# A change to a kernel

A Trainium2 kernel in raw Bass. Each change is traced through the code before it is run; then its result is given, and at the end why.

## The kernel

This version passes the check below. Parts that the changes do not touch are left out, as marked.

~~~python
import concourse.bass as bass
from concourse import mybir
from contextlib import ExitStack
F32 = mybir.dt.float32
F32R = mybir.dt.float32r
U32 = mybir.dt.uint32
ALU = mybir.AluOpType
ACT = mybir.ActivationFunctionType
AX = mybir.AxisListType
P = 128
D = 512
KC = D // P
DK = 32
HG = P // DK
NG = D // P
SQ = 224
QH = SQ // 2
SK = 750
KT = 6
KW = SK // KT
SKP = (KT - 1) * KW + P + 1
KSPLIT = (0, 376, SK)
# ... lines 23 to 25 left out
F = 1408
# ... lines 27 to 33 stand in the diff
TIE_DOWN = 1.0 - 2.0 ** -22
ROUND = 1.5 * 2.0 ** 22
QSTEPS = 9
def reached(engine, sem, count):
# ... lines 38 to 43 stand in the diff
        "shift": 9.92,
        "pv": (11.15, 13.92, 13.92),
# ... lines 46 to 139 left out
    at = PLACES[g % NG]
    return [(place, (kind, g, p)) for kind, places in (("pv", "pv"),) for p, place in enumerate(at[places])]
def slot_units(g, first, last):
    at = PLACES[g]
    placed = [(float(i), ("score", g, i // 4, i % 4)) for i in range(12)]
    def add(where, *units):
        places = where if isinstance(where, tuple) else (where,)
        placed.extend(zip(places, units))
# ... lines 148 to 164 left out
    for m, slot in enumerate(FFN_SLOTS):
# ... lines 166 to 175 left out
    if g == 1 and not last:
        add(at["norm"], ("norm", 1, 0), ("norm", 1, 1))
        add(at["norm2"], ("norm2", 1, 0), ("norm2", 1, 1))
    if g == 2 and not last:
# ... lines 180 to 185 stand in the diff
    if g < 2 or not last:
        add(at["k"], ("k", g + 2, 0), ("k", g + 2, 1))
        add(at["k_lo"], ("k_lo", g + 2, 0), ("k_lo", g + 2, 1))
        add(at["q"], ("q", g + 2))
        add(at["q_lo"], ("q_lo", g + 2))
        add(at["q"] + 0.05, ("mask_q", g + 2))
# ... lines 192 to 197 stand in the diff
    units = [("load_x", 0), ("load_w", 0), ("load_ctx", 0), ("load_w", 1), ("load_w", 2), ("load_w", 3)]
    units += [("ffn_load", 0), ("norm", 0, 0), ("norm", 0, 1), ("norm2", 0, 0), ("norm2", 0, 1)]
# ... lines 200 to 204 left out
    v = [("v", 0, 0, n) for n in range(KT)]
    units += m[0:2] + [("k", 1, 0)] + m[2:4] + [("k", 1, 1)] + m[4:5] + [("k_lo", 1, 0)] + m[5:6]
# ... lines 207 to 238 stand in the diff
    probs = [probs_whole[0:KW, p, :, :, :] for p in range(3)]
    in_values = values_whole[:, :, :, :].rearrange("p a b c -> p (a b c)")
    in_probs = probs_whole[:, :, :, :, :].rearrange("p a b c d -> p (a b c d)")
    w_raw = [idle[:, n * KC * D:(n + 1) * KC * D].rearrange("p (c d) -> p c d", c=KC)
# ... lines 243 to 250 stand in the diff
    fw_power = sb("fw_power", [P, share])
    fw_scales = [sb(f"fw_{n}", [P, share // BLK]) for n in ("amax", "scale", "inv_scale")]
    stats = sb("stats", [QH, 2, 6])
# ... lines 254 to 259 stand in the diff
    shift_rows = [q[:, :, :].rearrange("p h q -> p (h q)").rearrange("p (m c) -> p m c", c=P) for q in qstack]
# ... lines 261 to 265 left out
    made = {n: sem(f"{n}_made") for n in names}
    exp_done = sem("exp_done")
    hi_done = {n: sem(f"{n}_hi_done") for n in ("k", "q", "xt", "ctx", "sum")}
    lo_done = {n: sem(f"{n}_lo_done") for n in ("k", "q", "xt", "ctx", "sum")}
# ... lines 270 to 277 left out
    pow_steps = sem("ln_pow_steps")
    xn_done = sem("xn_done")
    bias_added = sem("res_bias_added")
    x1_done = sem("x1_done")
# ... lines 282 to 288 stand in the diff
    head_mask_made = sem("head_mask_made")
    masked = sem("q_masked")
    fw_loaded = [sem(f"fw_share_loaded{i}") for i in range(2)]
# ... lines 292 to 296 left out
    ident_made = sem("ident_made")
# ... lines 298 to 304 stand in the diff
        if kind == "v":
            return ((b + unit[1]) * 2 + unit[2]) * KT + unit[3]
        per = {"score": 12, "max": 2 * MT, "shift": 1, "k": 2, "q": 1, "pv": 3, "sum": 1}
        if kind in per:
# ... lines 309 to 311 left out
    def count(b, *unit):
        return index_of(unit, b) + 1
    def stack_count(b, t):
        return (b * (NG // 2) + t // 2 + 1) * 16 * STACK_DMAS
    def low_count(b, t):
# ... lines 317 to 322 stand in the diff
    def phases(engine, body):
        body(0, start_units(), [None, None], [None] * 3)
        v_end = [("v", 0, 0, KT - 2), ("v", 0, 0, KT - 1)]
        m_end = [("max", 0, 2 * MT - 2), ("max", 0, 2 * MT - 1), ("shift", 0, 0)]
# ... lines 327 to 335 stand in the diff
        def body(b, units, proj_last, max_last):
# ... lines 337 to 343 stand in the diff
                    proj_last[proj % 2] = u
# ... lines 345 to 425 left out
                elif kind == "pv":
# ... lines 427 to 432 left out
                    for k in range(2):
# ... lines 434 to 440 left out
                        for j in range(HG):
                            last = nc.tensor.matmul(pv_bank[j * DK:(j + 1) * DK, SQ:2 * SQ], ones[0:KW, :],
                                                    probs[p][:, j, k, :], start=False, stop=(kt == KT - 1),
                                                    skip_group_check=True)
# ... lines 445 to 450 stand in the diff
        pe.wait_ge(ones_stacked, 2)
        phases(pe, body)
    @block.scalar
# ... lines 454 to 463 stand in the diff
                    mx += 1
                if kind == "score":
                    p, j = u[2], u[3]
                    act.wait_ge(made["score"], count(b, *u))
# ... lines 468 to 501 left out
                elif kind == "heads_hi":
# ... lines 503 to 505 left out
                    nc.scalar.activation(o_part[0][:, t % NG, :], heads[:, :], ACT.Identity,
                                         bias=biases[:, 2, t % NG:t % NG + 1]).then_inc(hi_done["sum"], 1)
                elif kind == "split_w":
# ... lines 509 to 514 stand in the diff
        for par in range(2):
            nc.scalar.activation(kstack[par][SHIFT:STK, :, :], ones[SHIFT:STK, 0:HG].unsqueeze(2).to_broadcast(
                [MT, HG, SKP]), ACT.Copy).then_inc(ones_stacked, 1)
# ... lines 518 to 520 left out
    def _(dve):
        def body(b, units, proj_last, max_last):
            proj = mx = 0
# ... lines 524 to 530 stand in the diff
                    mbank = max_bank[mx % 3]
                    mx += 1
                if kind == "max":
                    m, kh = u[2] // 2, u[2] % 2
                    dve.wait_ge(made["max"], count(b, *u))
# ... lines 536 to 595 left out
                elif kind == "norm":
# ... lines 597 to 601 left out
                    nc.vector.bn_aggr(mean_var[:, u[2], :], stats[:, u[2], :]).then_inc(var_done, 1)
                elif kind == "ffn_quant":
                    chain = 3 * b + t
                    if u[2] == 1:
                        dve.wait_ge(fw_loaded[chain % 2], 16 * (chain // 2) + 16)
                    else:
# ... lines 608 to 613 stand in the diff
                    nc.vector.tensor_scalar(xn[:, u[2], :], xn[:, u[2], :], mean_var[:, u[2], 0:1],
                                            rstd[:, u[2]:u[2] + 1], ALU.subtract, ALU.mult).then_inc(xn_done, 1)
                elif kind == "out":
                    dve.wait_ge(made["out"], count(b, *u))
                    reached(dve, bias_added, 2 * (b + t) + u[2] + 1)
                    nc.vector.tensor_tensor(res[:, u[2], :], where[u][0:QH, :], res[:, u[2], :],
                                            ALU.add).then_inc(x1_done, 1)
# ... lines 621 to 637 left out
    def _(pool):
        def body(b, units, proj_last, max_last):
            for u in units:
                kind, t = u[0], u[1]
                if kind == "norm":
                    n = 2 * (b + t) + u[2]
                    pool.wait_ge(var_done, n + 1)
                    nc.gpsimd.tensor_tensor(rstd[:, u[2]:u[2] + 1], mean_var[:, u[2], 1:2], ln_consts[0:QH, 1:2],
                                            ALU.add).then_inc(pow_steps, 1)
# ... lines 647 to 652 stand in the diff
                    nc.gpsimd.tensor_tensor(q_masked[t % 2][:, :, :],
                                            q_part[t % 2][0][:, :].unsqueeze(1).to_broadcast([P, HG, SQ]),
                                            head_mask[:, :].unsqueeze(2).to_broadcast([P, HG, SQ]), ALU.mult)\
                        .then_inc(masked, 1)
                elif kind == "add_bias":
                    reached(pool, res_loaded, 16 * (b + t + 1))
                    for h in range(2):
                        nc.gpsimd.tensor_tensor(res[:, h, :], res[:, h, :], bo_rows[:, :], ALU.add)\
                            .then_inc(bias_added, 1)
        nc.gpsimd.memset(ident[:, :], 0.0).then_inc(ident_made, 1)
        for par in range(2):
            nc.gpsimd.memset(kstack[par][0:SHIFT, :, SK:SKP].bitcast(F32), 0.0).then_inc(pads_zeroed, 1)
        for part in ctx_part:
# ... lines 666 to 674 left out
    def _(sp):
        def share_of(weights, m, b):
            return weights[m].rearrange("r c -> (r c)").rearrange("(p b k) -> b p k", p=P, k=share)[
                bass.ds(b, 1), :, :].rearrange("b p k -> (b p) k")
        heads_of = [slice(j * DK, (j + 1) * DK) for j in range(HG)]
        def rows(tensor, b, h=None):
# ... lines 681 to 684 left out
        def body(b, units, proj_last, max_last):
            for u in units:
                kind, t = u[0], u[1]
                if kind == "load_w":
# ... lines 689 to 692 left out
                    if t == 0:
                        for n, src in enumerate((dram["bq"], dram["bk"], dram["bv"])):
                            sp.dma_start(biases[:, n, :], src).then_inc(small_loaded, 16)
                        sp.dma_start(bo_rows[:, :], dram["bo"].partition_broadcast(QH)).then_inc(small_loaded, 16)
# ... lines 697 to 709 stand in the diff
                        "b p c s -> (b p) c s")).then_inc(ctx_loaded, 16)
                elif kind == "load_x":
                    reached(sp, made["xt"], 2 * (b + t))
                    sp.dma_start(xn[:, :, :], rows(dram["x"], b + t)).then_inc(x_loaded, 16)
# ... lines 714 to 727 left out
                elif kind == "stack":
                    par = t % 2
                    for j in range(HG):
                        for r in range(2):
                            sp.dma_start(kstack[par][heads_of[r], j, 0:SK].bitcast(F32),
                                         k_part[par][0][heads_of[j], :].bitcast(F32)).then_inc(stacked[par], 16)
                        for r, qp in enumerate((0, 1, 0)):
# ... lines 735 to 743 stand in the diff
    amax, scale, inv = (s[:, 0:nb] for s in scales)
    power, t = (w[:, 0:width] for w in work)
    def blocks(ap):
        return ap.rearrange("p (n k) -> p n k", k=BLK)
    def spread(ap):
        return ap.unsqueeze(2).to_broadcast([P, nb, BLK])
    dve = nc.vector
    if n == 1:
        return dve.tensor_reduce(amax, blocks(x), AX.X, ALU.max, apply_absolute_value=True)
    if n == 2:
        return dve.tensor_scalar(scale, amax, 1.0 / 6.0, 1e-12, ALU.mult, ALU.max)
    if n == 3:
        return dve.reciprocal(inv, scale)
    if n == 4:
        return dve.scalar_tensor_tensor(blocks(a), blocks(x), TIE_DOWN, spread(inv), ALU.mult, ALU.mult)
    if n == 5:
        return dve.tensor_scalar(power.bitcast(U32), a.bitcast(U32), EXP_MASK, None, ALU.bitwise_and)
    if n == 6:
        return dve.tensor_scalar(power, power, 1.0, None, ALU.max)
    if n == 7:
        return dve.scalar_tensor_tensor(t, power, ROUND, a, ALU.mult, ALU.add)
# ... lines 765 to 835 stand in the diff
    def quant(*steps):
        return [("quant", n, s, has(-1), has(2)) for s in steps if has(-1) or has(2)]
    def when(k, *units):
        return list(units) if has(k) else []
    return [*when(3, ("load", n + 3)), *when(0, ("gate_up", n, 0)), *quant(1, 2),
            *when(-3, ("store", n - 3)), *quant(3, 4), *when(-1, ("load_res", n - 1)),
            *when(1, ("turn_x", n + 1)), *when(-2, ("turn_h", n - 2, 0, has(1))),
            *when(3, ("norm", n + 3)), *when(0, ("hidden", n, 0), ("gate_up", n, 1)),
            *quant(5), *when(1, ("turn_x_lo", n + 1)), *quant(6), *when(-2, ("turn_h_lo", n - 2, 0)),
            *when(-2, ("turn_h", n - 2, 1, has(1)), ("down", n - 2, 0), ("turn_h", n - 2, 2, has(1))),
            *quant(7), *when(0, ("hidden", n, 1)), *when(-2, ("turn_h_lo", n - 2, 1)),
            *when(3, ("normalize", n + 3)), *when(0, ("gate_up", n, 2)), *quant(8),
# ... lines 848 to 858 stand in the diff
        return ctx.enter_context(nc.psum_tensor(name, [P, 512], F32))
    def sem(name):
        return ctx.enter_context(nc.semaphore(name))
    W = F + D
    xn = [sb(f"f_xn{i}", [P, D]) for i in range(2)]
    hidden = sb("f_hidden", [P, W])
    scaled = sb("f_scaled", [P, W])
# ... lines 866 to 873 stand in the diff
    mean_var = sb("f_mean_var", [P, 2])
    rstd = sb("f_rstd", [P, 1])
    spacer = sb("f_spacer", [P, 1])
    gate_bank = [bank(f"gate_bank{i}") for i in range(2)]
# ... lines 878 to 893 stand in the diff
# ... lines 894 to 897 left out
# ... lines 898 to 905 stand in the diff
            body(tiles // 2 - 2, period_units(n, left=4 - n))
# ... lines 907 to 911 left out
    def by_chunk(ap):
        return ap.rearrange("p (m k) -> p m k", k=P)
# ... lines 914 to 919 stand in the diff
            for kind, n, *_rest in units:
                tile = 2 * i + n
                if kind == "load":
# ... lines 923 to 928 stand in the diff
                        .then_inc(res_loaded[n % 2], 16)
                elif kind == "store":
                    reached(sp, y_done, tile + 1)
                    sp.dma_start(ys[bass.ds(tile, 1), :, :].rearrange("a p d -> (a p) d"), res[n % 2][:, :])\
                        .then_inc(stored[n % 2], 16)
        phases(sp, body)
        for par in range(2):
            sp.wait_ge(stored[par], 16 * (tiles // 2))
    @block.tensor
    def _(pe):
        def body(i, units):
            for kind, n, *rest in units:
                tile = 2 * i + n
                if kind == "turn_x":
# ... lines 943 to 945 left out
                    for c in range(KC):
                        col = F + c * P
# ... lines 948 to 953 stand in the diff
                    par = (3 * n + c) % 2
# ... lines 955 to 965 left out
                elif kind == "turn_h":
# ... lines 967 to 976 left out
                    last.then_inc(h_turned, 1)
                elif kind == "down":
                    c = rest[0]
                    q = 3 * tile + c
# ... lines 981 to 986 stand in the diff
                                                    start=(m == 0 and k == 0), stop=(m == FC - 1 and k == 2))
                    last.then_inc(down_part, 1)
        phases(pe, body)
    @block.scalar
    def _(act):
        def body(i, units):
            for kind, n, *rest in units:
                tile = 2 * i + n
                if kind == "turn_x":
# ... lines 996 to 1001 stand in the diff
                    par = (3 * n + c) % 2
                    w = CH[c + 1] - CH[c]
                    act.wait_ge(gated, q + 1)
                    reached(act, hidden_done, q - 1)
                    nc.scalar.activation(act_gate[par][:, 0:w], gate_bank[par][:, 0:w],
                                         ACT.Silu).then_inc(silu_done, 1)
                elif kind == "turn_h":
                    c = rest[0]
                    q = 3 * tile + c
                    w = CH[c + 1] - CH[c]
                    act.wait_ge(h_turned, q + 1)
                    reached(act, down_part, q - 2)
                    nc.scalar.activation(hqt[0][:, CH[c] // P:CH[c + 1] // P, :],
                                         by_chunk(turn_bank[1 - c % 2][:, 0:w]), ACT.Copy).then_inc(h_hi, 1)
        phases(act, body)
    @block.gpsimd
    def _(pool):
        def body(i, units):
            for kind, n, *_rest in units:
                tile = 2 * i + n
                if kind == "norm":
                    pool.wait_ge(ln_steps, 2 * tile + 2)
                    nc.gpsimd.tensor_tensor(rstd[:, :], mean_var[:, 1:2], ln_consts[:, 1:2],
                                            ALU.add).then_inc(pow_steps, 1)
                    pool.wait_ge(pow_steps, 2 * tile + 1)
                    nc.gpsimd.tensor_tensor(rstd[:, :], rstd[:, :], ln_consts[:, 0:1],
                                            ALU.pow).then_inc(pow_steps, 1)
        phases(pool, body)
    @block.vector
    def _(dve):
        def body(i, units):
            for kind, n, *rest in units:
# ... lines 1034 to 1044 left out
                elif kind == "quant":
# ... lines 1046 to 1057 left out
                    cols = slice(0 if with_h else F, W if with_x else F)
# ... lines 1059 to 1064 stand in the diff
                                            xqt[n % 2][0][:, :, :].bitcast(F32), ALU.subtract).then_inc(x_lo, 1)
                elif kind == "hidden":
                    c = rest[0]
                    par = (3 * n + c) % 2
# ... lines 1069 to 1087 left out
def cross_attention_ffn(nc, dram, out):
    batches = dram["x"].shape[0]
    x1 = nc.dram_tensor("x1_scratch", (batches, SQ, D), F32, kind="Internal").ap()
    ffn_raw = [dram[n] for n in ("gate", "up", "down")]
    ffn_quant = [nc.dram_tensor(f"ffn_quant{n}", w.shape, F32, kind="Internal").ap() for n, w in enumerate(ffn_raw)]
    with ExitStack() as whole:
        def keep(name, shape, dt=F32):
            return whole.enter_context(nc.sbuf_tensor(name, shape, dt))
# ... lines 1096 to 1108 stand in the diff
    import concourse.bacc as bacc
    from concourse.bass_utils import run_bass_kernel_spmd
    nc = bacc.Bacc("TRN2", target_bir_lowering=False, num_devices=1, dynamic_dma_scratch_size=2048)
    batches = x.shape[0]
# ... lines 1113 to 1125 left out
    dram = {n: nc.dram_tensor(f"in_{n}", a.shape, mybir.dt.from_np(a.dtype), kind="ExternalInput").ap()
            for n, a in arrays.items()}
# ... lines 1128 to 1131 left out
~~~

## The check

Each version is built for the chip and then run in the instruction-level simulator with its race detector on. The run must end, and the outputs must be finite and agree with the reference within bounds. A version can fail by a data race, a semaphore race, a deadlock, NaN or inf, wrong values, a read of memory that it has not written, or a refusal by the build. The simulator fills memory that was never written with NaN and refuses most reads of bytes that still belong to an earlier tile.

## Change 1, to the kernel above

~~~diff
--- before.py
+++ after.py
@@ -27,7 +27,10 @@
 FC = F // P
 CH = (0, 512, 1024, F)
 BLK = 16
-WU = 2 * FC + FC
+RAWS = 3
+OPERANDS = 6 * KC * D + 2 * KC * SKP + 2 * KC * SQ
+EARLY = 2 * 2 * KC * P
+GATE_UP = [(n, i) for lo in (0, 4, 8) for n in (0, 1) for i in range(lo, min(lo + 4, FC))]
 EPS = 1e-5
 PASSES = ((0, 0), (0, 1), (1, 0))
 EXP_MASK = 0x7F800000
@@ -38,6 +41,7 @@
     if not isinstance(count, int) or count > 0:
         engine.wait_ge(sem, count)
 FFN_SLOTS = (0, 1, 3)
+PROJECTIONS = ("k", "q", "v", "xt", "out", "turn", "first_turn")
 PLACES = (
     {
         "max": (0.33, 0.37, 0.51, 1.8, 1.99, 2.05, 4.01, 4.64, 4.69, 6.6, 6.7, 7.57, 8.2, 8.79),
@@ -180,6 +184,9 @@
         add(at["ctx"], *[("ctx", 1, c) for c in range(KC)])
         add(at["xt"], ("xt", 1, 0), ("xt", 1, 1))
         add(at["xt_lo"], ("xt_lo", 1, 0), ("xt_lo", 1, 1))
+    if last:
+        for place, unit in LAST_UNITS[g]:
+            add(place, unit)
     if g == 3:
         add(at["load_res"], ("load_res", 0))
         add(at["add_bias"], ("add_bias", 0))
@@ -192,6 +199,22 @@
         ahead, half = g // 2, 1 - g // 2
         add(at["v"], *[("v", ahead, half, 3 * (g % 2) + n) for n in range(3)])
     return [unit for _, unit in sorted(placed, key=lambda item: item[0])]
+def last_units():
+    placed = [(0, 5.0, ("first_load", 0)), (0, 5.0, ("first_load", 1))]
+    placed += [(2, 0.45, ("turn_load", j)) for j in range(RAWS)]
+    for j in range(len(GATE_UP) - 1):
+        g, at = (2, 1.2 + 1.08 * j) if j < 10 else (3, 0.2 + 1.08 * (j - 10))
+        placed.append((g, at, ("turn", j)))
+        placed.append((g, at + 0.35, ("turn_hi", j)))
+        placed.append((g, at + 0.7, ("turn_lo", j)))
+        if j + RAWS < len(GATE_UP):
+            placed.append((g, at + 0.1, ("turn_load", j + RAWS)))
+    placed += [(2, 0.5 + 0.6 * i, ("first_norm", i)) for i in range(2)]
+    placed += [(2, 1.8 + 0.6 * i, ("first_norm2", i)) for i in range(2)]
+    placed += [(2, 3.2 + 0.9 * s, ("first_quant", 0, s + 1)) for s in range(QSTEPS)]
+    placed += [(3, 1.0, ("first_turn", 0)), (3, 1.3, ("first_turn_hi", 0)), (3, 1.9, ("first_turn_lo", 0))]
+    placed += [(3, 2.2 + 0.9 * s, ("first_quant", 1, s + 1)) for s in range(QSTEPS)]
+    return [[(at, unit) for slot, at, unit in placed if slot == g] for g in range(NG)]
 def batch_units(first, last):
     return [u for g in range(NG) for u in slot_units(g, first, last)]
 def start_units():
@@ -207,32 +230,41 @@
     units += [("q", 1), ("mask_q", 1), ("k_lo", 1, 1)] + m[6:8] + [("q_lo", 1), ("split_w", 3), ("need_w", 3)]
     units += v[0:1] + m[8:10] + v[1:2] + m[10:12] + v[2:3] + m[12:13] + v[3:4] + m[13:14]
     return units + v[4:6] + [("shift", 0, 0)]
+LAST_UNITS = last_units()
 END_UNITS = [unit for place, unit in sorted(attend_units(NG - 1), key=lambda item: item[0]) if place >= 12]
-END_UNITS += [("ffn_store", 2), ("inverse", 3, 0), ("inverse", 3, 1), ("heads", 3), ("heads_hi", 3), ("sum_lo", 3), ("out", 0, 0), ("out", 0, 1)]
+END_UNITS += [("turn", 21), ("turn_hi", 21), ("ffn_store", 2), ("first_turn", 1), ("inverse", 3, 0), ("inverse", 3, 1), ("heads", 3), ("heads_hi", 3), ("sum_lo", 3), ("first_turn_hi", 1), ("turn_lo", 21), ("first_turn_lo", 1), ("out", 0, 0), ("out", 0, 1)]
 END_UNITS += [("store_x1", 0, 0), ("store_x1", 0, 1)]
-def attention(nc, ctx, dram, ident, ln_consts, x1, ffn_raw, ffn_quant, batches):
+def attention(nc, ctx, dram, ident, ln_consts, x1, ffn_raw, ffn_quant, batches, region, ctx_raw, early, gate_up, xqt, fs):
     def sb(name, shape, dt=F32):
         return ctx.enter_context(nc.sbuf_tensor(name, shape, dt))
     def bank(name):
         return ctx.enter_context(nc.psum_tensor(name, [P, 512], F32))
     def sem(name):
         return ctx.enter_context(nc.semaphore(name))
-    w_hi_lo = [[sb(f"w{n}_{h}", [P, KC, D], F32R) for h in ("hi", "lo")] for n in ("k", "q", "v", "o")]
+    taken = [0, 0]
+    def take(whole, rows, cols):
+        n = 0 if whole is region else 1
+        at = taken[n]
+        taken[n] += rows * cols
+        flat = whole[:, at:at + rows * cols]
+        return flat if rows == 1 else flat.rearrange("p (r c) -> p r c", r=rows)
+    w_hi_lo = [[take(region, KC, D) for h in range(2)] for n in range(3)]
+    w_hi_lo.append([sb(f"wo_{h}", [P, KC, D], F32R) for h in ("hi", "lo")])
     W_K, W_Q, W_V, W_O = range(4)
     kstack = [sb(f"kstack{i}", [STK, HG, SKP], F32R) for i in range(2)]
-    ctx_hi = sb("ctx_hi", [P, KC, SKP], F32R)
-    ctx_lo = sb("ctx_lo", [P, KC, SKP], F32R)
+    ctx_hi = take(region, KC, SKP)
+    ctx_lo = take(region, KC, SKP)
     ones = sb("ones", [P, DK])
     head_mask = sb("head_mask", [P, HG])
     biases = sb("biases", [P, 3, KC])
     bo_rows = sb("bo_rows", [QH, D])
-    ctx_raw = sb("ctx_raw", [P, KC, SK])
+    xt_part = [take(region, KC, SQ) for h in range(2)]
     ctx_part = (ctx_hi, ctx_lo)
     qstack = [sb(f"qstack{i}", [STK, HG, SQ], F32R) for i in range(2)]
     k_low = sb("k_low", [P, SK], F32R)
-    k_part = [[sb(f"k_high{i}", [P, SK], F32R), k_low] for i in range(2)]
-    q_masked = [sb(f"q_masked{i}", [P, HG, SQ], F32R) for i in range(2)]
-    q_part = [[sb(f"q_part{i}{h}", [P, SQ], F32R) for h in range(2)] for i in range(2)]
+    k_part = [[take(early, 1, SK), k_low], [sb("k_high1", [P, SK], F32R), k_low]]
+    q_masked = [take(early, HG, SQ), sb("q_masked1", [P, HG, SQ], F32R)]
+    q_part = [[take(early, 1, SQ) for h in range(2)], [sb(f"q_part1{h}", [P, SQ], F32R) for h in range(2)]]
     values_whole = sb("values", [P, 2, KT, 256])
     values = values_whole[0:KW, :, :, :]
     probs_whole = sb("probs", [P, 3, HG, 2, SQ])
@@ -243,8 +275,8 @@
              for idle, n in ((in_values, 0), (in_probs, 0), (in_probs, 1), (in_values, 0))]
     heads = sb("heads", [P, SQ])
     o_part = [sb(f"o_part{h}", [P, NG, SQ], F32R) for h in range(2)]
-    xn = sb("xn", [QH, 2, D])
-    xt_part = [sb(f"xt_part{h}", [P, KC, SQ], F32R) for h in range(2)]
+    xn_whole = sb("xn", [P, 2, D])
+    xn = xn_whole[0:QH, :, :]
     res = sb("res", [QH, 2, D])
     share = F * D // (P * batches)
     fw_share = [sb(f"fw_share{i}", [P, share]) for i in range(2)]
@@ -254,6 +286,12 @@
     mean_var = sb("mean_var", [QH, 2, 2])
     rstd = sb("rstd", [QH, 2])
     spacer = sb("spacer", [P, 1])
+    turn_raw = [sb(f"turn_raw{r}", [P, D]) for r in range(RAWS)]
+    first_scaled, first_power, first_round = [in_values[:, n * D:(n + 1) * D] for n in range(3)]
+    first_scales = [sb(f"first_{n}", [P, D // BLK]) for n in ("amax", "scale", "inv_scale")]
+    first_stats = sb("first_stats", [P, 2, 6])
+    first_mean_var = sb("first_mean_var", [P, 2, 2])
+    first_rstd = sb("first_rstd", [P, 2])
     row_max = sb("row_max", [P, MT, 2])
     neg_max = sb("neg_max", [P, P])
     masked_columns = [q[:, :, :].rearrange("p h q -> p (h q)") for q in q_masked]
@@ -282,7 +320,7 @@
     ctx_loaded = sem("ctx_loaded")
     x_loaded = sem("x_loaded")
     res_loaded = sem("res_loaded")
-    x1_stored = sem("x1_stored")
+    x1_stored = fs["x1_stored"]
     stacked = [sem(f"stacked{i}") for i in range(2)]
     low_stacked = sem("low_stacked")
     neg_zeroed = sem("neg_max_zeroed")
@@ -298,7 +336,11 @@
     pads_zeroed = sem("pads_zeroed")
     ones_stacked = sem("ones_stacked")
     fw_steps = sem("fw_quant_steps")
-    fw_stored = [sem(f"fw_share_stored{i}") for i in range(2)]
+    fw_stored = fs["fw_stored"]
+    turn_loaded = [sem(f"turn_loaded{r}") for r in range(RAWS)]
+    turned = sem("weight_turned")
+    turn_hi = sem("weight_hi_done")
+    turn_lo = sem("weight_lo_done")
     STACK_DMAS = 5 * HG
     def index_of(unit, b):
         kind = unit[0]
@@ -317,6 +359,12 @@
         return (b * NG + t + 1) * 16 * HG
     def freed(engine, unit, b):
         kind = unit[0]
+        if kind == "turn":
+            engine.wait_ge(turn_lo, unit[1] + 1)
+            return
+        if kind == "first_turn":
+            engine.wait_ge(fs["x_lo"], unit[1] + 1)
+            return
         done = {"k": lo_done["k"], "q": lo_done["q"], "xt": lo_done["xt"], "v": v_copied, "out": x1_done,
                 "max": max_reduced, "shift": shift_copied}[kind]
         reached(engine, done, count(b, *unit))
@@ -327,9 +375,9 @@
         body(0, batch_units(True, False), list(v_end), list(m_end))
         for b in range(1, batches - 1):
             body(b, batch_units(False, False), list(v_end), list(m_end))
-        v_last = [("v", 0, 1, KT - 2), ("v", 0, 1, KT - 1)]
         body(batches - 1, batch_units(False, True), list(v_end), list(m_end))
-        body(batches - 1, END_UNITS, v_last, [None] * 3)
+        w_last = [u for u in batch_units(False, True) if u[0] in PROJECTIONS][-2:]
+        body(batches - 1, END_UNITS, w_last, [None] * 3)
     block = ctx.enter_context(nc.Block())
     @block.tensor
     def _(pe):
@@ -337,7 +385,7 @@
             proj = mx = 0
             for u in units:
                 kind, t = u[0], u[1]
-                if kind in ("k", "q", "v", "xt", "out"):
+                if kind in PROJECTIONS:
                     out = proj_bank[proj % 2]
                     if proj_last[proj % 2] is not None:
                         freed(pe, proj_last[proj % 2], b)
@@ -445,6 +493,18 @@
                     last.then_inc(made["pv"], 1)
                 elif kind == "need_w":
                     pe.wait_ge(w_lo_done, t + 1)
+                elif kind == "turn":
+                    pe.wait_ge(turn_loaded[t % RAWS], 16 * (t // RAWS) + 16)
+                    for c in range(KC):
+                        last = nc.tensor.transpose(out[:, c * P:(c + 1) * P], turn_raw[t % RAWS][:, c * P:(c + 1) * P],
+                                                   ident[:, :])
+                    last.then_inc(turned, 1)
+                elif kind == "first_turn":
+                    pe.wait_ge(fs["q_steps"], QSTEPS * (t + 1))
+                    for c in range(KC):
+                        last = nc.tensor.transpose(out[:, c * P:(c + 1) * P], first_scaled[:, c * P:(c + 1) * P],
+                                                   ident[:, :])
+                    last.then_inc(fs["x_turned"], 1)
         pe.wait_ge(consts_made, 3)
         pe.wait_ge(ident_made, 2)
         pe.wait_ge(pads_zeroed, 4)
@@ -454,10 +514,12 @@
     def _(act):
         def body(b, units, proj_last, max_last):
             proj = mx = 0
+            where = {}
             for u in units:
                 kind, t = u[0], u[1]
-                if kind in ("k", "q", "v", "xt", "out"):
+                if kind in PROJECTIONS:
                     src = proj_bank[proj % 2]
+                    where[u] = src
                     proj += 1
                 if kind in ("max", "shift"):
                     mbank = max_bank[mx % 3]
@@ -509,6 +571,18 @@
                     act.wait_ge(w_loaded[t], 16)
                     nc.scalar.activation(w_hi_lo[t][0][:, :, :], w_raw[t], ACT.Copy)\
                         .then_inc(w_hi_done, 1)
+                elif kind == "turn_hi":
+                    n, i = GATE_UP[t]
+                    act.wait_ge(turned, t + 1)
+                    nc.scalar.activation(gate_up[n][0][:, :, i * P:(i + 1) * P],
+                                         where[("turn", t)][:, :].rearrange("p (c k) -> p c k", c=KC),
+                                         ACT.Copy).then_inc(turn_hi, 1)
+                elif kind == "first_turn_hi":
+                    act.wait_ge(fs["x_turned"], t + 1)
+                    if t == 0:
+                        act.wait_ge(stacked[0], stack_count(b, 2))
+                    nc.scalar.activation(xqt[t][0], where[("first_turn", t)][:, :].rearrange("p (c k) -> p c k", c=KC),
+                                         ACT.Copy).then_inc(fs["x_hi"], 1)
                 elif kind == "need_w" and t == 3:
                     act.wait_ge(w_lo_done, 4)
         act.wait_ge(consts_made, 3)
@@ -524,7 +598,7 @@
             where = {}
             for u in units:
                 kind, t = u[0], u[1]
-                if kind in ("k", "q", "v", "xt", "out"):
+                if kind in PROJECTIONS:
                     where[u] = proj_bank[proj % 2]
                     proj += 1
                 if kind in ("max", "shift"):
@@ -608,6 +682,37 @@
                         dve.wait_ge(fw_steps, QSTEPS * chain + u[2] - 1)
                     part = fw_share[chain % 2][:, :]
                     quantize_step(nc, u[2], part, part, part, (fw_power, fw_share[chain % 2]), fw_scales).then_inc(fw_steps, 1)
+                elif kind == "turn_lo":
+                    n, i = GATE_UP[t]
+                    dve.wait_ge(turn_hi, t + 1)
+                    nc.vector.tensor_tensor(gate_up[n][1][:, :, i * P:(i + 1) * P],
+                                            where[("turn", t)][:, :].rearrange("p (c k) -> p c k", c=KC),
+                                            gate_up[n][0][:, :, i * P:(i + 1) * P].bitcast(F32),
+                                            ALU.subtract).then_inc(turn_lo, 1)
+                elif kind == "first_norm":
+                    dve.wait_ge(fs["x_loaded"][t], 16)
+                    nc.vector.bn_stats(first_stats[:, t, :], xn_whole[:, t, :]).then_inc(fs["ln_steps"], 1)
+                    dve.wait_ge(fs["ln_steps"], 2 * t + 1)
+                    nc.vector.memset(spacer[:, :], 0.0)
+                    nc.vector.bn_aggr(first_mean_var[:, t, :], first_stats[:, t, :]).then_inc(fs["ln_steps"], 1)
+                elif kind == "first_norm2":
+                    dve.wait_ge(fs["pow_steps"], 2 * t + 2)
+                    nc.vector.tensor_scalar(xn_whole[:, t, :], xn_whole[:, t, :], first_mean_var[:, t, 0:1],
+                                            first_rstd[:, t:t + 1], ALU.subtract, ALU.mult).then_inc(fs["x_normed"], 1)
+                elif kind == "first_quant":
+                    if u[2] > 1:
+                        dve.wait_ge(fs["q_steps"], QSTEPS * t + u[2] - 1)
+                    else:
+                        dve.wait_ge(fs["x_normed"], t + 1)
+                        dve.wait_ge(made["pv"], count(b, "pv", 1, 2))
+                    if t == 1 and u[2] == 4:
+                        dve.wait_ge(fs["x_turned"], 1)
+                    quantize_step(nc, u[2], xn_whole[:, t, :], first_scaled, first_scaled, (first_power, first_round),
+                                  first_scales).then_inc(fs["q_steps"], 1)
+                elif kind == "first_turn_lo":
+                    dve.wait_ge(fs["x_hi"], t + 1)
+                    nc.vector.tensor_tensor(xqt[t][1], where[("first_turn", t)][:, :].rearrange("p (c k) -> p c k", c=KC),
+                                            xqt[t][0].bitcast(F32), ALU.subtract).then_inc(fs["x_lo"], 1)
                 elif kind == "norm2":
                     n = 2 * (b + t) + u[2]
                     dve.wait_ge(pow_steps, 2 * n + 2)
@@ -647,6 +752,13 @@
                     pool.wait_ge(pow_steps, 2 * n + 1)
                     nc.gpsimd.tensor_tensor(rstd[:, u[2]:u[2] + 1], rstd[:, u[2]:u[2] + 1], ln_consts[0:QH, 0:1],
                                             ALU.pow).then_inc(pow_steps, 1)
+                elif kind == "first_norm":
+                    pool.wait_ge(fs["ln_steps"], 2 * t + 2)
+                    nc.gpsimd.tensor_tensor(first_rstd[:, t:t + 1], first_mean_var[:, t, 1:2], ln_consts[:, 1:2],
+                                            ALU.add).then_inc(fs["pow_steps"], 1)
+                    pool.wait_ge(fs["pow_steps"], 2 * t + 1)
+                    nc.gpsimd.tensor_tensor(first_rstd[:, t:t + 1], first_rstd[:, t:t + 1], ln_consts[:, 0:1],
+                                            ALU.pow).then_inc(fs["pow_steps"], 1)
                 elif kind == "mask_q":
                     pool.wait_ge(hi_done["q"], count(b, "q", t))
                     reached(pool, made["max"], count(b, "max", t - 2, 2 * MT - 1))
@@ -697,13 +809,25 @@
                 elif kind == "ffn_load":
                     chain = 3 * b + t
                     reached(sp, fw_stored[chain % 2], 16 * (chain // 2))
-                    sp.dma_start(fw_share[chain % 2][:, :], share_of(ffn_raw, chain % 3, chain // 3))\
+                    sp.dma_start(fw_share[chain % 2][:, :], share_of(ffn_raw, chain // batches, chain % batches))\
                         .then_inc(fw_loaded[chain % 2], 16)
                 elif kind == "ffn_store":
                     chain = 3 * b + t
                     sp.wait_ge(fw_steps, QSTEPS * (chain + 1))
-                    sp.dma_start(share_of(ffn_quant, chain % 3, chain // 3), fw_share[chain % 2][:, :])\
+                    sp.dma_start(share_of(ffn_quant, chain // batches, chain % batches), fw_share[chain % 2][:, :])\
                         .then_inc(fw_stored[chain % 2], 16)
+                elif kind == "first_load":
+                    sp.wait_ge(made["xt"], 2 * batches)
+                    sp.wait_ge(x1_stored, 64)
+                    sp.dma_start(xn_whole[:, t, :], x1.rearrange("b s d -> (b s) d").rearrange("(n p) d -> n p d", p=P)[
+                        bass.ds(t, 1), :, :].rearrange("a p d -> (a p) d")).then_inc(fs["x_loaded"][t], 16)
+                elif kind == "turn_load":
+                    if t < 2:
+                        sp.wait_ge(fw_stored[t], 16 * batches)
+                    n, i = GATE_UP[t]
+                    reached(sp, turned, t - RAWS + 1)
+                    sp.dma_start(turn_raw[t % RAWS][:, :], ffn_quant[n].rearrange("(i p) k -> i p k", p=P)[
+                        bass.ds(i, 1), :, :].rearrange("a p k -> (a p) k")).then_inc(turn_loaded[t % RAWS], 16)
                 elif kind == "load_ctx":
                     reached(sp, lo_done["ctx"], KC * (b + t))
                     sp.dma_start(ctx_raw[:, :, :], dram["ctx"][bass.ds(b + t, 1), :, :, :].rearrange(
@@ -735,9 +859,6 @@
                             sp.dma_start(qstack[par][heads_of[r], j, :].bitcast(F32),
                                          q_part[par][qp][heads_of[j], :].bitcast(F32)).then_inc(stacked[par], 16)
         phases(sp, body)
-        sp.wait_ge(x1_stored, 32 * batches)
-        for stored in fw_stored:
-            sp.wait_ge(stored, 16 * 3 * batches // 2)
 def quantize_step(nc, n, x, a, out, work, scales):
     width = x.shape[1]
     nb = width // BLK
@@ -765,71 +886,6 @@
     if n == 8:
         return dve.scalar_tensor_tensor(t, power, -ROUND, t, ALU.mult, ALU.add)
     return dve.tensor_tensor(blocks(out), blocks(t), spread(scale), ALU.mult)
-def feed_forward_weights(nc, ctx, ffn_quant, ffn, ident):
-    raw = [[ctx.enter_context(nc.sbuf_tensor(f"fw_raw{r}{n}", [P, D], F32)) for n in range(3)] for r in range(2)]
-    banks = [ctx.enter_context(nc.psum_tensor(f"fw_bank{n}", [P, D], F32)) for n in range(3)]
-    loaded = [[ctx.enter_context(nc.semaphore(f"fw_loaded{r}{n}")) for n in range(3)] for r in range(2)]
-    turned = ctx.enter_context(nc.semaphore("fw_turned"))
-    hi_done = ctx.enter_context(nc.semaphore("fw_hi_done"))
-    lo_done = ctx.enter_context(nc.semaphore("fw_lo_done"))
-    block = ctx.enter_context(nc.Block())
-    def place(n, part, i):
-        if n == 2:
-            return ffn[2][part][:, bass.ds(i, 1), :].rearrange("p a (m n) -> p (a m) n", m=KC)
-        return ffn[n][part][:, :, bass.ds(i * P, P)]
-    def trips(engine, body):
-        body(0, 0, 0)
-        with engine.Fori(0, FC // 2) as i:
-            body(2 * i + 1, 1, i)
-            body(2 * i + 2, 0, i + 1)
-    @block.sync
-    def _(sp):
-        views = [ffn_quant[0].rearrange("(i p) k -> i p k", p=P), ffn_quant[1].rearrange("(i p) k -> i p k", p=P),
-                 ffn_quant[2].rearrange("(m p) (j k) -> j p m k", p=P, k=P)]
-        def body(i, r, earlier):
-            for n in range(3):
-                reached(sp, turned, 3 * i - 5 + n)
-                if n == 2:
-                    sp.dma_start(raw[r][2][:, :].rearrange("p (m k) -> p m k", k=P),
-                                 views[2][bass.ds(i, 1), :, :, :].rearrange("a p m k -> (a p) m k"))\
-                        .then_inc(loaded[r][n], 16)
-                else:
-                    sp.dma_start(raw[r][n][:, :], views[n][bass.ds(i, 1), :, :].rearrange("a p k -> (a p) k"))\
-                        .then_inc(loaded[r][n], 16)
-        body(0, 0, 0)
-        body(1, 1, 0)
-        body(2, 0, 1)
-        with sp.Fori(1, FC // 2) as i:
-            body(2 * i + 1, 1, i)
-            body(2 * i + 2, 0, i + 1)
-    @block.tensor
-    def _(pe):
-        def body(i, r, earlier):
-            for n in range(3):
-                unit = 3 * i + n
-                pe.wait_ge(loaded[r][n], 16 * earlier + 16)
-                reached(pe, lo_done, unit - 2)
-                for c in range(KC):
-                    last = nc.tensor.transpose(banks[n][:, c * P:(c + 1) * P], raw[r][n][:, c * P:(c + 1) * P],
-                                               ident[:, :])
-                last.then_inc(turned, 1)
-        trips(pe, body)
-    @block.scalar
-    def _(act):
-        def body(i, r, earlier):
-            for n in range(3):
-                act.wait_ge(turned, 3 * i + n + 1)
-                nc.scalar.activation(place(n, 0, i), banks[n][:, :].rearrange("p (c k) -> p c k", c=KC),
-                                     ACT.Copy).then_inc(hi_done, 1)
-        trips(act, body)
-    @block.vector
-    def _(dve):
-        def body(i, r, earlier):
-            for n in range(3):
-                dve.wait_ge(hi_done, 3 * i + n + 1)
-                nc.vector.tensor_tensor(place(n, 1, i), banks[n][:, :].rearrange("p (c k) -> p c k", c=KC),
-                                        place(n, 0, i).bitcast(F32), ALU.subtract).then_inc(lo_done, 1)
-        trips(dve, body)
 def period_units(n, first=None, left=None):
     def has(k):
         return (first is None or first + k >= 0) and (left is None or k < left)
@@ -848,11 +904,21 @@
             *when(-2, ("turn_h_lo", n - 2, 2)),  *when(0, ("hidden", n, 2)),
             *when(-2, ("down", n - 2, 1), ("down", n - 2, 2)), *quant(9)]
 def ffn_start_units():
-    def quant(n):
-        return [("quant", n, s, False, True) for s in range(1, QSTEPS + 1)]
-    return [("load", 0), ("load", 1), ("norm", 0), ("normalize", 0), *quant(-2), ("turn_x", 0), ("load", 2),
-            ("norm", 1), ("normalize", 1), *quant(-1), ("turn_x_lo", 0), ("norm", 2), ("normalize", 2)]
-def feed_forward(nc, ctx, x1, out, ffn, ident, ln_consts, tiles):
+    return [("load", 2)] + [("down_load", i) for i in range(RAWS)] + [("norm", 2), ("normalize", 2)]
+def with_down(units, turns):
+    out = []
+    left = list(turns)
+    for u in units:
+        out.append(u)
+        if u[0] == "gate_up":
+            now, left = left[:2], left[2:]
+            for i in now:
+                out += [("down_turn", i)] + ([("down_load", i + RAWS)] if i + RAWS < FC else [])
+        if u[0] == "hidden":
+            now = [i for i in turns if ("down_turn", i) in out and ("down_turn_lo", i) not in out]
+            out += [("down_turn_lo", i) for i in now]
+    return out + [("down_turn_lo", i) for i in turns if ("down_turn_lo", i) not in out]
+def feed_forward(nc, ctx, x1, out, ffn, ident, ln_consts, tiles, ffn_quant, xqt, fs):
     def sb(name, shape, dt=F32):
         return ctx.enter_context(nc.sbuf_tensor(name, shape, dt))
     def bank(name):
@@ -866,8 +932,8 @@
     work = [sb(f"f_{n}", [P, W]) for n in ("power", "round")]
     scales = [sb(f"f_{n}", [P, W // BLK]) for n in ("amax", "scale", "inv_scale")]
     quantized = sb("f_quantized", [P, W])
-    xqt = [[sb(f"f_xqt{i}{h}", [P, KC, P], F32R) for h in range(2)] for i in range(2)]
     hqt = [sb(f"f_hqt{h}", [P, FC, P], F32R) for h in range(2)]
+    down_raw = [hqt[r // 2][:, (r % 2) * KC:(r % 2 + 1) * KC, :].bitcast(F32) for r in range(RAWS)]
     act_gate = [sb(f"f_act_gate{i}", [P, 512]) for i in range(2)]
     res = [sb(f"f_res{i}", [P, D]) for i in range(2)]
     stats = sb("f_stats", [P, 6])
@@ -878,16 +944,20 @@
     up_bank = [bank(f"up_bank{i}") for i in range(2)]
     turn_bank = [bank(f"turn_bank{i}") for i in range(2)]
     down_bank = [bank(f"down_bank{i}") for i in range(2)]
-    x_loaded = [sem(f"f_x_loaded{i}") for i in range(2)]
+    x_loaded = fs["x_loaded"]
     res_loaded = [sem(f"f_res_loaded{i}") for i in range(2)]
     stored = [sem(f"f_stored{i}") for i in range(2)]
-    ln_steps = sem("f_ln_steps")
-    pow_steps = sem("f_pow_steps")
-    x_normed = sem("f_x_normed")
-    q_steps = sem("f_quant_steps")
-    x_turned = sem("f_x_turned")
-    x_hi = sem("f_x_hi")
-    x_lo = sem("f_x_lo")
+    ln_steps = fs["ln_steps"]
+    pow_steps = fs["pow_steps"]
+    x_normed = fs["x_normed"]
+    q_steps = fs["q_steps"]
+    x_turned = fs["x_turned"]
+    x_hi = fs["x_hi"]
+    x_lo = fs["x_lo"]
+    down_loaded = [sem(f"f_down_loaded{r}") for r in range(RAWS)]
+    down_turned = sem("f_down_turned")
+    down_hi = sem("f_down_hi")
+    down_lo = sem("f_down_lo")
     gated = sem("f_gate_up_made")
     silu_done = sem("f_silu_done")
     hidden_done = sem("f_hidden_done")
@@ -898,8 +968,9 @@
     y_done = sem("f_y_done")
     def phases(engine, body):
         body(0, ffn_start_units())
-        for n in range(3):
-            body(0, period_units(n, first=n))
+        body(0, with_down([u for u in period_units(0, first=0) if u[0] not in ("turn_x", "turn_x_lo")], range(6)))
+        body(0, with_down(period_units(1, first=1), range(6, FC)))
+        body(0, period_units(2, first=2))
         with engine.Fori(1, tiles // 2 - 2) as i:
             body(i, period_units(1) + period_units(2))
         for n in range(1, 6):
@@ -914,6 +985,7 @@
     block = ctx.enter_context(nc.Block())
     @block.sync
     def _(sp):
+        batches = x1.shape[0]
         xs = x1.rearrange("b s d -> (b s) d").rearrange("(n p) d -> n p d", p=P)
         ys = out.rearrange("b s d -> (b s) d").rearrange("(n p) d -> n p d", p=P)
         def body(i, units):
@@ -923,6 +995,14 @@
                     reached(sp, x_normed, tile - 1)
                     sp.dma_start(xn[n % 2][:, :], xs[bass.ds(tile, 1), :, :].rearrange("a p d -> (a p) d"))\
                         .then_inc(x_loaded[n % 2], 16)
+                elif kind == "down_load":
+                    if n == 0:
+                        sp.wait_ge(fs["x1_stored"], 32 * batches)
+                        for par in range(2):
+                            sp.wait_ge(fs["fw_stored"][par], 16 * 3 * batches // 2)
+                    reached(sp, down_turned, n - RAWS + 1)
+                    sp.dma_start(down_raw[n % RAWS], ffn_quant[2].rearrange("(m p) (j k) -> j p m k", p=P, k=P)[
+                        bass.ds(n, 1), :, :, :].rearrange("a p m k -> (a p) m k")).then_inc(down_loaded[n % RAWS], 16)
                 elif kind == "load_res":
                     reached(sp, stored[n % 2], 16 * (i + n // 2))
                     sp.dma_start(res[n % 2][:, :], xs[bass.ds(tile, 1), :, :].rearrange("a p d -> (a p) d"))\
@@ -948,6 +1028,13 @@
                         last = nc.tensor.transpose(turn_bank[0][:, c * P:(c + 1) * P], quantized[:, col:col + P],
                                                    ident[:, :])
                     last.then_inc(x_turned, 1)
+                elif kind == "down_turn":
+                    pe.wait_ge(down_loaded[n % RAWS], 16 * (n // RAWS) + 16)
+                    reached(pe, down_lo, n - 1)
+                    for c in range(KC):
+                        last = nc.tensor.transpose(down_bank[n % 2][:, c * P:(c + 1) * P], down_raw[n % RAWS][:, c, :],
+                                                   ident[:, :])
+                    last.then_inc(down_turned, 1)
                 elif kind == "gate_up":
                     c = rest[0]
                     q = 3 * tile + c
@@ -981,6 +1068,7 @@
                     reached(pe, h_lo, q + 1)
                     if c == 0:
                         reached(pe, y_done, tile)
+                        pe.wait_ge(down_lo, FC)
                     for m in range(CH[c] // P, CH[c + 1] // P):
                         for k, (hs, ws) in enumerate(PASSES):
                             last = nc.tensor.matmul(down_bank[n % 2][:, :], hqt[hs][:, m, :], ffn[2][ws][:, m, :],
@@ -996,6 +1084,10 @@
                     act.wait_ge(x_turned, tile + 1)
                     nc.scalar.activation(xqt[n % 2][0][:, :, :], by_chunk(turn_bank[0][:, :]),
                                          ACT.Copy).then_inc(x_hi, 1)
+                elif kind == "down_turn":
+                    act.wait_ge(down_turned, n + 1)
+                    nc.scalar.activation(ffn[2][0][:, n, :].rearrange("p (m k) -> p m k", m=KC),
+                                         by_chunk(down_bank[n % 2][:, :]), ACT.Copy).then_inc(down_hi, 1)
                 elif kind == "gate_up":
                     c = rest[0]
                     q = 3 * tile + c
@@ -1059,6 +1151,12 @@
                     blks = slice(cols.start // BLK, cols.stop // BLK)
                     quantize_step(nc, step, hidden[:, cols], scaled[:, cols], quantized[:, cols],
                                   [w[:, cols] for w in work], [s[:, blks] for s in scales]).then_inc(q_steps, 1)
+                elif kind == "down_turn_lo":
+                    dve.wait_ge(down_hi, n + 1)
+                    nc.vector.tensor_tensor(ffn[2][1][:, n, :].rearrange("p (m k) -> p m k", m=KC),
+                                            by_chunk(down_bank[n % 2][:, :]),
+                                            ffn[2][0][:, n, :].rearrange("p (m k) -> p m k", m=KC).bitcast(F32),
+                                            ALU.subtract).then_inc(down_lo, 1)
                 elif kind == "turn_x_lo":
                     dve.wait_ge(x_hi, tile + 1)
                     nc.vector.tensor_tensor(xqt[n % 2][1][:, :, :], by_chunk(turn_bank[0][:, :]),
@@ -1096,13 +1194,26 @@
         ident = keep("ident", [P, P])
         ln_consts = keep("ln_consts", [P, 2])
         with ExitStack() as ctx:
-            attention(nc, ctx, dram, ident, ln_consts, x1, ffn_raw, ffn_quant, batches)
-        ffn = [[keep(f"ffn_{n}_{h}", [P, KC, F] if n != "down" else [P, FC, D], F32R) for h in ("hi", "lo")]
-               for n in ("gate", "up", "down")]
+            region = ctx.enter_context(nc.sbuf_tensor("attention_operands", [P, OPERANDS], F32R))
+            ctx_raw = ctx.enter_context(nc.sbuf_tensor("ctx_raw", [P, KC, SK], F32))
+        gate_up_whole = keep("gate_up", [P, OPERANDS + KC * SK], F32R)
+        early = keep("early", [P, EARLY + 2 * P], F32R)
+        gate_up = [[gate_up_whole[:, (2 * n + h) * KC * F:(2 * n + h + 1) * KC * F].rearrange("p (c f) -> p c f", c=KC)
+                    for h in range(2)] for n in range(2)]
+        xqt = [[early[:, (2 * i + h) * KC * P:(2 * i + h + 1) * KC * P].rearrange("p (c k) -> p c k", c=KC)
+                for h in range(2)] for i in range(2)]
+        def sem(name):
+            return whole.enter_context(nc.semaphore(name))
+        fs = {n: sem(f"f_{n}") for n in ("ln_steps", "pow_steps", "x_normed", "q_steps", "x_turned", "x_hi", "x_lo",
+                                         "x1_stored")}
+        fs["x_loaded"] = [sem(f"f_x_loaded{i}") for i in range(2)]
+        fs["fw_stored"] = [sem(f"fw_share_stored{i}") for i in range(2)]
         with ExitStack() as ctx:
-            feed_forward_weights(nc, ctx, ffn_quant, ffn, ident)
+            attention(nc, ctx, dram, ident, ln_consts, x1, ffn_raw, ffn_quant, batches, region, ctx_raw, early, gate_up,
+                      xqt, fs)
+        down = [keep(f"ffn_down_{h}", [P, FC, D], F32R) for h in ("hi", "lo")]
         with ExitStack() as ctx:
-            feed_forward(nc, ctx, x1, out, ffn, ident, ln_consts, batches * SQ // P)
+            feed_forward(nc, ctx, x1, out, [*gate_up, down], ident, ln_consts, batches * SQ // P, ffn_quant, xqt, fs)
 def kernel(x, ctx_1024, L0_xattn_Wq, L0_xattn_bq, L0_xattn_Wk, L0_xattn_bk, L0_xattn_Wv, L0_xattn_bv,
            L0_xattn_Wo, L0_xattn_bo, L0_ffn_w_gate, L0_ffn_w_up, L0_ffn_w_down):
     import numpy as np
~~~

### Trace

1. Hunks in order.
 - Constants: RAWS, OPERANDS, EARLY, GATE_UP, PROJECTIONS.
 - Units: last-batch units `first_*` and `turn*`; END_UNITS extended.
 - `attention`: w k/q/v, ctx_hi/lo, xt_part carved from `region`; k_high0, q_masked0, q_part0 from `early`; xn widened to 128 partitions; turn_raw and first_* buffers; semaphores turned, turn_hi, turn_lo, shared `fs`.
 - `freed` gets two kinds; w_last replaces v_last; engine branches on PE, ACT, DVE, Pool, SP.
 - The final SP waits of attention are deleted.
 - `feed_forward_weights` is deleted; down weights turn inside `feed_forward` through down_raw (aliases hqt) and down_bank.
 - Top level: gate_up_whole overlays freed attention space, and early is shared by attention's tensors and xqt.

2. Overlay sizes. SKP = 5*125+129 = 754. OPERANDS = 12288+6032+1792 = 20112, plus ctx_raw 3000 = 23112. gate_up needs 4*4*1408 = 22528, so it fits. early holds 750+896+448 = 2094 of 2304; xqt needs 2048. The reuse of released addresses implies a stack-like allocator.

3. Can `turn_hi` overwrite weights still read? In the last batch k, q and the half-1 v units appear tied to slots 0 and 1. Turns start in slot 2. The Trainium skill's TensorE page says matmuls complete in program order, so `act.wait_ge(turned, t + 1)` covers earlier PE reads of the region.

4. Bank parity at END. Projections in the last batch: k 4, q 2, v 6, out 2 (as the t=-1 indexing suggests), turn 21, first_turn 1, total 36. Even, so w_last = turn 19 on bank 0 and turn 20 on bank 1, at places 9.92 and 11.0. END then uses turn 21 on 0, first_turn 1 on 1, out on 0 and 1, freed by turn_lo 22 and x_lo 2. DVE issues both lo steps before `out`. No cycle appears.

5. early. xqt[0] covers 0:1024, that is k_high0 and part of q_masked0. `act.wait_ge(stacked[0], stack_count(b, 2))` closes the stack DMA reads for both k_high0 and q_part0. The max matmuls of t=2 precede first_turn on PE. xqt[1] at 1024:2048 comes later on the same ACT.

6. first_quant scratch is values half 0 (columns 0:1536). Step 1 waits made["pv"] for (1,2), the last pv of that half. t=1 step 2 waits q_steps 9+2-1 = 10, which needs step 9 of t=0 and step 1 of t=1. Step 4 of t=1 waits x_turned 1, so PE has read first_scaled before it is rewritten.

7. Counts entering feed_forward: ln_steps 4, pow_steps 4, x_normed 2, q_steps 18, x_turned, x_hi, x_lo 2 each, x_loaded 16 each. Load 2 lifts x_loaded[0] to 32. With the start units' norm 2 and normalize 2, this equals the state after the old start units plus turn_x 1, which is filtered from period 0. It matches.

8. turn_load of gate and up. Shares are now numbered chain // batches, so chains 0..2*batches-1 cover n=0 and 1, batches per parity; `16 * batches` is right. `first_load` waits 64, the four stores of batches 0 and 1; load 2 reads rows 256..383, inside batch 1. Whether later stores were serialized by load_res lies in omitted lines.

9. down_raw aliases hqt. turn_h of tile 0 begins in period 2, after all eleven down_turn units on PE and ACT. PE banks: down_turn n waits down_lo n-1 (n=2 waits 1), and `down` waits down_lo FC. DVE issues down_turn_lo after each hidden, so no cycle.

10. Space at attention's peak, in floats: ident and ln_consts 130, operands 23112, early 2304. The attention tensors reach 26812 before res, then res 1024, fw 3*share + 3*share/16, turn_raw 1536, the small ones about 275. With batches 16 (share 352) the total is about 225.3 KB (225260 bytes); with 8 (share 704) about 229.7 KB. The limit is 229376 - 2048 = 227328 if the scratch parameter is the only deduction. The tile counts suit either, and batches is not printed, so a refusal is possible but not established.

11. Removed waits. The old attention ended with `sp.wait_ge(x1_stored, 32 * batches)` and both fw_stored waits. They moved to `down_load` with n == 0, which stands after `("load", 2)` on SP and gates only later SP DMAs. The final x1 stores read attention's `res` in SBUF by DMA. Does anything written before that wait land on `res`?

12. Addresses from the common base after early, in bytes. Attention: wo 16384, kstack 24128, ones, head_mask, biases, bo_rows 2240, qstack 7168, k_low and k_high1 6000, q_masked1 3584, q_part1 1792, values 12288, probs 21504, heads 896, o_part 7168, xn 4096. res therefore starts at about 107248 and ends at about 111344; its h=0 half ends at about 109296. Feed forward: down 45056, f_xn 4096, hidden and scaled 15360, work 15360, scales 1440, quantized 7680, hqt 11264, act_gate 4096, f_res 4096. f_stats starts at 108448. Small padding does not move it out of res h=0. Share size does not enter.

13. Who writes f_stats first? DVE `("norm", 2)` in the start units. It waits x_loaded[0] at 32, raised by load 2. Load 2 waits only x_normed and was issued after the store, on SP. The Trainium skill's DMA page says completion is not FIFO per issuing engine and only the full semaphore count shows that a DMA is done. No printed wait joins x1_stored to DVE before this write. A Block end synchronises engines; nothing printed makes it wait for DMAs. f_mean_var, f_rstd and f_spacer fall in the same range.

14. fw_store of the last chain reads fw_share1, beyond 111344, above the feed-forward tensors, so it is not overlapped. f_res1 overlaps res but its load follows the moved wait on SP.

15. Weighing: the unordered pair, last x1 store reading res against the DVE write of f_stats, exists on every schedule in the dependency sense. A refusal for space depends on an unprinted batch count and would come first if it held. The forecast is a data race.

Verdict before the run: it fails with a data race (chance of passing: 27 in 100).

### Result

The version passed the check. It also gave the right result on a Trainium2 chip.

## Why change 1 passed

A near version failed with a data race:

~~~text
PsumBankConflict: PSUM bank conflict (core 0): Activation READ(turn_bank0) and the earlier PE WRITE(turn_bank0) both use PSUM bank 4, partitions 0-31, and nothing orders them: the earlier instruction is PE instruction #10820 and engine Activation is only synchronized with PE instructions through #10816.
Prior Instruction I-24494 :  PE Matmult out=[dt.float32@turn_bank0_set+384:[[512, 128], [1, 128]]] in=[dt.float32@ident_set:[[128, 128], [1, 128]], dt.float32@f_quantized_set+1792:[[1920, 128], [1, 128]]] start_tensor_calc=True stop_tensor_calc=True is_transpose=True tile_size=(128, 128) tile_position=(0, 0)  update:S[f_x_turned]++1
[cut]
~~~

From that version to this one:

~~~diff
--- before.py
+++ after.py
@@ -969,5 +969,5 @@
     def phases(engine, body):
         body(0, ffn_start_units())
-        body(0, with_down(period_units(0, first=0), range(6)))
+        body(0, with_down([u for u in period_units(0, first=0) if u[0] not in ("turn_x", "turn_x_lo")], range(6)))
         body(0, with_down(period_units(1, first=1), range(6, FC)))
         body(0, period_units(2, first=2))
~~~

`attention` now prepares tiles 0 and 1 itself. After its last `first_turn` units, `fs["x_turned"]`, `fs["x_hi"]` and `fs["x_lo"]` each stand at 2, and `feed_forward` uses the same semaphores. Period 0 would still issue `("turn_x", 1)` and `("turn_x_lo", 1)`. The first of these makes ACT run `act.wait_ge(x_turned, tile + 1)`, which asks for 2. That value is already there, so the wait orders nothing. The filter `if u[0] not in ("turn_x", "turn_x_lo")` removes both units. The next turn is tile 2 in period 1, which asks for 3, a value that only its own PE transposes supply.

The near version lacks only that filter. Its message names the result: ACT reads `turn_bank0`, PE writes it at `+384` from `f_quantized_set+1792` (1408 + 384, the fourth chunk), and ACT is synchronized with PE only through #10816, not #10820. The rule comes from the code and the message: a wait orders a read only if the count it asks for includes the producer's own increment or one that comes only after the producer has completed.

Step 13's pair is likely closed by a DMA queue rule. The Trainium skill's DMA page says that when a later descriptor completes, earlier ones in that engine's queue have finished reading. A store of 112 partitions and load 2 of 128 would both use 16 engines. The store's lines are left out, and no run isolates this.

The trace in hindsight. Step 13 went wrong. Apart from small padding, its addresses recount correctly: `res` starts at 107248 and `f_stats` at 108448. It then took "completion is not FIFO per issuing engine" to mean that a finished load 2 says nothing of the earlier store. The hazard is a store's read of `res` against a later write, and the same page guarantees the earlier descriptor's reads. Load 2's destination, `f_xn0`, spans 128 partitions and `QH` is 112, both divisible by 16, so load 2's full count plausibly covers the store on every engine. Step 15's "exists on every schedule" therefore did not follow.

Step 7 reached the decisive line, "turn_x 1, which is filtered from period 0", but only matched totals. It never said that an unfiltered unit would meet `x_turned` at 2 at once. Step 10 left refusal open; the build took the kernel, so its sum for 8 batches (229748 bytes) is not this run, if its limit is right.

To carry over. When work moves to an earlier phase that shares its counting semaphores, check that the old units are gone and that each remaining wait whose producer still runs in the later phase asks for a count not yet reached. For a DMA's SBUF read before a reuse, ask whether a later awaited DMA on the same queue and the same engines already guarantees that the read has finished.
